# A change to a kernel

A Trainium2 kernel in raw Bass. Each change is traced through the code before it is run; then its result is given, and at the end why.

## The inputs

The reference program's inputs, by name, type and shape:

~~~text
x: float32 [8, 256, 256]
ctx_1024: float32 [8, 120, 256]
mask_BxSxS2_bk1: bool [8, 256, 120]
L0_xattn_Wq: float32 [256, 1024]
L0_xattn_bq: float32 [1024]
L0_xattn_Wk: float32 [256, 1024]
L0_xattn_bk: float32 [1024]
L0_xattn_Wv: float32 [256, 1024]
L0_xattn_bv: float32 [1024]
L0_xattn_Wo: float32 [1024, 256]
L0_xattn_bo: float32 [256]
L0_ffn_Wg: float32 [256, 8]
L0_ffn_W1: float32 [8, 256, 1024]
L0_ffn_b1: float32 [8, 1024]
L0_ffn_W2: float32 [8, 1024, 256]
L0_ffn_b2: float32 [8, 256]
L0_ffn_Ws1: float32 [256, 1024]
L0_ffn_bs1: float32 [1024]
L0_ffn_Ws2: float32 [1024, 256]
L0_ffn_bs2: float32 [256]
~~~

## The kernel

This version passes the check below. Parts that the changes do not touch are left out, as marked.

~~~python
import concourse.bass as bass
from concourse import mybir
from contextlib import ExitStack
F32 = mybir.dt.float32
F32R = mybir.dt.float32r
BF16 = mybir.dt.bfloat16
I32 = mybir.dt.int32
U32 = mybir.dt.uint32
U8 = mybir.dt.uint8
ALU = mybir.AluOpType
ACT = mybir.ActivationFunctionType
AX = mybir.AxisListType
def xattn_moe_kernel(nc, x, ctx_in, mask, wq, bq, wk, bk, wv, bv, wo, bo,
                     wg, w1, b1, w2, b2, ws1, bs1, ws2, bs2, out):
    B, S, C = x.shape
# ... lines 16 to 18 left out
    P = 128
    KC = C // P
    PAIRS = HD // P
    TILES = B * S // P
    GB = 2
    G = B // GB
    GT = TILES // G
    QT = S // P
    GW = GT * P
# ... lines 28 to 31 left out
    NE = wg.shape[1]
    F = w1.shape[2]
    NF = F // P
    TE = TILES * NE
    NBLK = 2 * TILES + NE - 1
# ... lines 37 to 45 stand in the diff
    es = ExitStack()
    with es:
        def sem(name):
            return es.enter_context(nc.semaphore(name))
        def sb(name, shape, dt, stack=es):
# ... lines 51 to 63 stand in the diff
        wq_lo, wq_hi = sb("wq_lo", [P, WCOLS], F32R, w), sb("wq_hi", [P, WCOLS], F32R, w)
        wo_lo, wo_hi = sb("wo_lo", [P, WCOLS], F32R, w), sb("wo_hi", [P, WCOLS], F32R, w)
        w.close()
        wv_raw, _wv = sb("wv_raw", [P, WCOLS], F32), sb("wv_rest", [P, WCOLS], F32)
        wk_raw, _wk = sb("wk_raw", [P, WCOLS], F32), sb("wk_rest", [P, WCOLS], F32)
        wq_raw, w1b1 = sb("wq_raw", [P, WCOLS], F32), sb("w1b1", [P, WCOLS], F32)
        wo_raw, w1b3 = sb("wo_raw", [P, WCOLS], F32), sb("w1b3", [P, WCOLS], F32)
        aT_hi = sb("aT_hi", [P, PAIRS, GW], F32R)
        aT_lo = sb("aT_lo", [P, PAIRS, GW], F32R)
        xT_hi = sb("xT_hi", [P, KC, GW], F32R)
        xT_lo = sb("xT_lo", [P, KC, GW], F32R)
        xg = sb("xg", [P, GT, C], F32)
        bias_t = sb("bias_t", [P, NBIAS], F32)
        brows = sb("brows", [NBIAS, P], F32)
        bo_bc = sb("bo_bc", [P, C], F32)
# ... lines 79 to 85 stand in the diff
        l2 = sb("l2", [2 * NE, GW], F32)
        stats = sb("stats", [P, GT, 6], F32)
        mv = sb("mv", [P, GT, 2], F32)
# ... lines 89 to 102 left out
        ones8 = sb("ones8", [P, NE], F32)
# ... lines 104 to 107 left out
        AHEAD = 8
# ... lines 109 to 111 left out
        w2s = nc.dram_tensor("w2s", (2 * NE * P, NF * C), F32, kind="Internal").ap()
        slots = nc.dram_tensor("slots", (NBLK * P, ROW), F32, kind="Internal").ap()
# ... lines 114 to 123 left out
        qh = sb("qh", [P, 2, GW], F32, a)
# ... lines 125 to 127 left out
        a.close()
        z.close()
        zs = ExitStack()
        zs_front = sb("zs_front", [P, (2 * (G - 1) - 1) * KC * GW], F32, zs)
# ... lines 132 to 144 stand in the diff
        rm = {n: sb("rm_" + n, [P, TILES], F32, am) for n in ("m", "sum", "rs", "m1", "t1", "m2", "t2", "den", "rden", "w1", "w2", "p1", "p2")}
        assign = sb("assign", [P, NE, TILES], BF16, am)
        inc = sb("inc", [P, NE, TILES], F32, am)
        pos = sb("pos", [P, NE, TILES], F32, am)
        falling = sb("falling", [P, NE], F32, am)
# ... lines 150 to 159 stand in the diff
        zm.close()
        ps = ExitStack()
        def pb(name):
            return ps.enter_context(nc.psum_tensor(name, [P, 512], F32))
        bank_q, bank_k, bank_m, bank_o = pb("bank_q"), pb("bank_k"), pb("bank_m"), pb("bank_o")
        bank_s = [pb("bank_s0"), pb("bank_s1")]
# ... lines 166 to 180 stand in the diff
        ctx_v = ctx_in.rearrange("b k c -> k b c")
        out_f = out.rearrange("b s c -> (b s) c")
# ... lines 183 to 185 left out
        PIECES = []
        quarters = lambda t, h: t[:, :].rearrange("p (k n) -> p k n", k=KC)[:, :, h * HALF // 2:(h + 1) * HALF // 2]
        for name, h, part in (("k", 0, 2), ("q", 0, 2), ("v", 0, 1), ("v", 1, 1), ("q", 1, 2), ("k", 1, 2), ("q", 1, 1), ("k", 1, 1)):
            src, homes = {"q": (wq, (wq_raw, wq_lo, wq_hi)), "k": (wk, (wk_raw, wk_lo, wk_hi)), "v": (wv, (wv_raw, wv_lo, wv_hi))}[name]
            width = HALF // part
# ... lines 191 to 197 stand in the diff
        NP = NF * C // CW
        w2_cols = lambda half, c: w2s[(half * NE + c // NP) * P:(half * NE + c // NP + 1) * P, c % NP * CW:(c % NP + 1) * CW]
# ... lines 200 to 202 left out
        b1_all = bias_t[:, 3 * PAIRS + NF:].rearrange("p (e f) -> p e f", e=NE)
        def x_banks(g):
            return bank_q, bank_k if g else bank_o
# ... lines 206 to 209 left out
        def three(o, st, mo, first, last):
            nc.tensor.matmul(o, st(0), mo(0), start=first, stop=False)
            nc.tensor.matmul(o, st(0), mo(1), start=False, stop=False)
            return nc.tensor.matmul(o, st(1), mo(0), start=False, stop=last)
# ... lines 214 to 217 left out
        def wait_normalized(eng, stat):
            for g in range(G):
                if ln1_stat(g) == stat:
                    eng.wait_ge(s["ln1"], GT * (g + 1))
# ... lines 222 to 233 left out
        with nc.Block() as block:
            @block.sync
            def _(sp):
                def load_piece(i):
                    src, raw, _, _ = PIECES[i]
# ... lines 239 to 277 left out
                sp.dma_start(slots.rearrange("(b p) n -> p b n", p=P), padrow[:, :].rearrange("p (a n) -> p a n", a=1)
                             .broadcast_to([P, NBLK, ROW])).then_inc(s["padded"], 16)
                for n in range(N):
# ... lines 281 to 286 left out
                    if n == N - PAIRS:
                        sp.wait_ge(s["vp"], 4 * G)
                        sp.dma_start(cols(wv_raw, F), rows_v(ws1)).then_inc(s["ws1_in"], 16)
                sp.wait_ge(s["qk_k"], N)
# ... lines 291 to 306 stand in the diff
                for part in range(NF // W2_PART):
                    load_expert(0, part)
                sp.wait_ge(s["yp"], G * GT)
                store(3)
                def landed(e, part):
# ... lines 312 to 322 stand in the diff
                sp.wait_ge(s["outst"], 16 * G)
            @block.gpsimd
            def _(pool):
                pool.dma_start(bo_bc[:, :], bo.rearrange("(a n) -> a n", a=1).broadcast_to([P, C])).then_inc(s["bo_in"], 16)
                pool.dma_start(bs2_bc[:, :], bs2.rearrange("(a n) -> a n", a=1).broadcast_to([P, C])).then_inc(s["bs2_in"], 16)
                def rsqrt(stat):
                    pool.wait_ge(s["dv_ag"], stat * GT + GT)
                    nc.gpsimd.tensor_tensor(vareps[:, :], mv[:, :, 1], epst[:, :], ALU.add).then_inc(s["ve"], 1)
# ... lines 331 to 334 left out
                    nc.gpsimd.tensor_tensor(mneg[:, :], mv[:, :, 0], mone[:, :], ALU.mult).then_inc(s["dv_ms"], 1)
                    pool.wait_ge(s["dv_ms"], stat + 1)
                    pool.wait_ge(s["dv_rs"], stat + 1)
                    nc.gpsimd.tensor_tensor(nbias[:, :], mneg[:, :], rstd[:, :], ALU.mult).then_inc(s["dv_nb"], 1)
                def add_row(dst, src, row, done):
                    nc.gpsimd.tensor_tensor(dst, src, row[:, :].rearrange("p (a c) -> p a c", a=1).broadcast_to([P, 2, C]),
                                            ALU.add).then_inc(s[done], 1)
# ... lines 342 to 361 left out
                    nc.gpsimd.tensor_copy(ph[:, c % 2, :], praw[:, c % 2, :]).then_inc(s["p_hi"], 1)
                    pool.wait_ge(s["p_hi"], c + 1)
                    nc.gpsimd.tensor_tensor(pl[:, c % 2, :], praw[:, c % 2, :], ph[:, c % 2, :].bitcast(F32), ALU.subtract).then_inc(s["p_lo"], 1)
# ... lines 365 to 425 left out
                def hidden_lo(n):
                    pool.wait_ge(s["h_hi"], n + 1)
                    nc.gpsimd.tensor_tensor(hT_lo[:, n % NF, :], sh[:, n % 2, :], hT_hi[:, n % NF, :].bitcast(F32),
                                            ALU.subtract).then_inc(s["h_lo_pool"], 1)
# ... lines 430 to 433 left out
                pool.wait_ge(s["placed"], 1)
                pool.wait_ge(s["half"], 2)
                pool.wait_ge(s["padded"], 16)
                for t in range(TILES):
                    for c in range(2):
                        nc.gpsimd.indirect_dma_start(
                            out=slots, out_offset=bass.IndirectOffsetOnAxis(ap=place[:, c, t:t + 1].bitcast(U32), axis=0),
                            in_=xrows[:, t, :], in_offset=None).then_inc(s["scat"], 16)
# ... lines 442 to 457 stand in the diff
                def sums(tile, tiles):
                    for t in tiles:
# ... lines 460 to 467 left out
                def normalize(tile, done, stat, dst, tiles=range(GT)):
                    dve.wait_ge(s["dv_rs"], stat + 1)
                    for t in tiles:
                        nc.vector.tensor_scalar(dst(t), tile(t), mv[:, t, 0:1], rstd[:, t:t + 1],
                                                ALU.subtract, ALU.mult).then_inc(s[done], 1)
                def piece_lo(i):
                    dve.wait_ge(s["w_hi"], i + 1)
                    _, raw, low, high = PIECES[i]
                    nc.vector.tensor_tensor(low, raw, high.bitcast(F32), ALU.subtract).then_inc(s["w_lo"], 1)
                def add_mask(g):
# ... lines 478 to 480 left out
                    nc.vector.tensor_scalar(maskb[:, :, :], masku[:, :, :],
                                            MASKED, None, ALU.mult).then_inc(s["mb"], 1)
# ... lines 483 to 616 left out
                def link(ins):
                    steps[0] += 1
                    ins.then_inc(s["rdve"], 1)
                    dve.wait_ge(s["rdve"], steps[0])
                def over(v, n):
                    return v.rearrange("p (t a) -> p t a", a=1).broadcast_to([P, v.shape[1], n])
# ... lines 623 to 647 left out
                link(nc.vector.tensor_reduce(rm["sum"][:, :], rt["p"][:, :, :], AX.X, ALU.add))
# ... lines 649 to 666 left out
                link(nc.vector.tensor_tensor(rm["w1"][:, :], rm["m1"][:, :], rm["rden"][:, :], ALU.mult))
# ... lines 668 to 671 left out
                def shared_sum(g):
                    for t in range(GT):
# ... lines 674 to 677 left out
                        nc.vector.scalar_tensor_tensor(out=xa, in0=bank_d[t][:, 0:C], scalar=SHARED, in1=xa,
                                                       op0=ALU.mult, op1=ALU.add).then_inc(s["ysum"], 1)
                shared_sum(0)
                dve.wait_ge(s["rpre"], 1)
                pre = bank_m[:, 0:TE].rearrange("p (e t) -> p e t", t=TILES)
                tot = bank_m[:, TE:2 * TE].rearrange("p (e t) -> p e t", t=TILES)
                flat1 = lambda v: v.rearrange("p e t -> p (e t)")
                link(nc.vector.tensor_tensor_scan(flat1(inc[:, :, :]), flat1(reset[:, :, :]), bank_m[:, TE:2 * TE], 0.0, ALU.mult, ALU.add))
# ... lines 686 to 709 stand in the diff
                        if n >= POOL_LO:
# ... lines 711 to 745 stand in the diff
                row = 0
                for v in (bq, bk, bv, bs1):
# ... lines 748 to 752 left out
                def piece_hi(i, part=slice(None)):
                    act.wait_ge(wraw_in[i], 16)
                    nc.scalar.activation(PIECES[i][3][:, part, :], PIECES[i][1][:, part, :], ACT.Copy).then_inc(s["w_hi"], 1)
                def x_turned(g):
                    for k in range(KC):
                        act.wait_ge(s["xt"], g * KC + k + 1)
                        nc.scalar.activation(xT_hi[:, k, :], x_banks(g)[k][:, :], ACT.Copy).then_inc(s["xt_hi"], 1)
                def c_turned(g):
                    act.wait_ge(s["ct"], g + 1)
                    nc.scalar.activation(cT_hi[:, :, :], bank_m[:, 0:KC * GB * SK], ACT.Copy).then_inc(s["ct_hi"], 1)
                def values(g, h):
                    act.wait_ge(s["vp"], 4 * g + 2 * h + 1)
                    nc.scalar.activation(vals[:, 0, h * 512:(h + 1) * 512], (bank_m, bank_t[0])[h][0:SK, :], ACT.Copy).then_inc(s["v_act"], 1)
# ... lines 766 to 779 left out
                def exps(n):
                    for h in range(2):
# ... lines 782 to 784 left out
                        for t in range(GT):
                            st = (slice(None), n % 2, h, slice(t, t + 1))
                            last = nc.scalar.activation(pr[:, n % 2, h, t, :], bank_s[h][:, t * SK:(t + 1) * SK], ACT.Exp,
                                                        bias=nmax[st], accum_out=ssum[st])
# ... lines 789 to 813 left out
                for n in range(N):
# ... lines 815 to 829 left out
                    if n == 0:
# ... lines 831 to 836 left out
                        nc.scalar.activation(wg_hl[:, :, 0:NE], wg_raw[:, :, :], ACT.Copy).then_inc(s["wg_in"], 1)
# ... lines 838 to 852 left out
                    if g + 1 == G and 2 <= p < 6:
                        shared_hi("ws1", wv_raw, wv_hi, p - 2)
                a_hi(N - 2)
# ... lines 856 to 861 stand in the diff
                    if n >= 2:
                        wait_h_lo(act, n - 2)
                    nc.scalar.activation(sh[:, n % 2, :], bank_s[n % 2][:, :], ACT.Silu, bias=bs1c[:, f:f + 1]).then_inc(s["silu"], 1)
                    act.wait_ge(s["silu"], n + 1)
                    if n == 0:
                        act.wait_ge(s["wo_d"], 2 * G)
                    nc.scalar.activation(hT_hi[:, f, :], sh[:, n % 2, :], ACT.Copy).then_inc(s["h_hi"], 1)
# ... lines 869 to 915 stand in the diff
                    pe.wait_ge(s["ln1"], (g + 1) * GT)
                    if g:
# ... lines 918 to 1136 left out
                    nc.tensor.matmul(bank_m[:, TE:2 * TE], onesb[:, :], a_, start=True, stop=True).then_inc(s["rpre"], 1)
# ... lines 1138 to 1154 left out
                for n in range(G * NF):
# ... lines 1156 to 1164 left out
                        logits_turn(G - 1)
                    if n == NF + 1:
                        prefix()
# ... lines 1168 to 1215 stand in the diff
    import numpy as _np
    import concourse.bacc as _bacc
# ... lines 1218 to 1221 left out
    for name in _INS:
        a = _np.ascontiguousarray(inputs[name])
        arrays[f"in_{name}"] = a
        args.append(nc.dram_tensor(f"in_{name}", a.shape, _mybir.dt.from_np(a.dtype), kind="ExternalInput").ap())
# ... lines 1226 to 1230 left out
~~~

## The check

Each version is built for the chip and then run in the instruction-level simulator with its race detector on. The run must end, and the outputs must be finite and agree with the reference within bounds. A version can fail by a data race, a semaphore race, a deadlock, NaN or inf, wrong values, a read of memory that it has not written, or a refusal by the build. The simulator fills memory that was never written with NaN and refuses most reads of bytes that still belong to an earlier tile.

## Change 1, to the kernel above

~~~diff
--- before.py
+++ after.py
@@ -37,9 +37,22 @@
     NOBODY = B * S
     ROW = C + 9
     MASKED = -1e30
-    U = 4
     XU = 16
-    YW = 3
+    YW = 4
+    NW, NN, WR = TILES, NE - 1, 2 * P
+    SEQ = []
+    for w in range(NW):
+        SEQ.append((True, w))
+        if w >= 3 and w % 2:
+            SEQ.append((False, (w - 3) // 2))
+    NS = len(SEQ)
+    assert NS == NW + NN
+    TILE0 = [sum(2 if w else 1 for w, _ in SEQ[:n]) for n in range(NS + 1)]
+    UNIT0 = [sum(4 if w else 2 for w, _ in SEQ[:n]) for n in range(NS + 1)]
+    SLOT_OF = [n for n in range(NS) for _ in range(TILE0[n], TILE0[n + 1])]
+    ROWS = [r for wide, j in SEQ for r in ((2 * j, 2 * j + 1) if wide else (2 * NW + j,))]
+    WIDE_AT = [n for n in range(NS) if SEQ[n][0]]
+    NARROW_AT = [n for n in range(NS) if not SEQ[n][0]]
     WCOLS = KC * HD
     HALF = HD // 2
     NBIAS = 3 * PAIRS + NF + NE * NF
@@ -51,13 +64,15 @@
             return stack.enter_context(nc.sbuf_tensor(name, shape, dt))
         ident = sb("ident", [P, P], F32)
         identb = sb("identb", [P, P], BF16)
-        xall = sb("xall", [P, TILES, C], F32)
+        xl = ExitStack()
+        xall = sb("xall", [P, TILES, C], F32, xl)
+        xl.close()
+        hh_lo = sb("hh_lo", [P, 2, 4, 512], F32R)
         r = ExitStack()
         xrows = sb("xrows", [P, TILES, ROW], F32, r)
         r.close()
-        hh_hi = sb("hh_hi", [P, 2, NF, P], F32R)
-        hh_lo = sb("hh_lo", [P, 2, NF, P], F32R)
-        _xr = sb("xrows_rest", [P, TILES * ROW - 4 * NF * P], F32)
+        hh_hi = sb("hh_hi", [P, 2, 4, 512], F32R)
+        _xr = sb("xrows_rest", [P, TILES * ROW - 2 * 4 * 512], F32)
         w = ExitStack()
         wv_lo, wv_hi = sb("wv_lo", [P, WCOLS], F32R, w), sb("wv_hi", [P, WCOLS], F32R, w)
         wk_lo, wk_hi = sb("wk_lo", [P, WCOLS], F32R, w), sb("wk_hi", [P, WCOLS], F32R, w)
@@ -79,7 +94,7 @@
         bs2_bc = sb("bs2_bc", [P, C], F32)
         padrow = sb("padrow", [P, ROW], F32)
         startsi = sb("startsi", [P, NE], I32)
-        ebi = sb("ebi", [P, 2, NBLK], I32)
+        ebi = sb("ebi", [P, 2, NS], I32)
         lg = sb("lg", [P, TILES, NE], F32)
         wg_raw = sb("wg_raw", [P, KC, NE], F32)
         wg_hl = sb("wg_hl", [P, KC, 2 * NE], F32R)
@@ -132,13 +147,13 @@
         praw = sb("praw", [P, 2, CW], F32, zs)
         zs.close()
         zm = ExitStack()
-        hbT = sb("hbT", [P, 2, NF, P], F32, zm)
+        hbT = sb("hbT", [P, 4, 512], F32, zm)
         b2_bc = sb("b2_bc", [P, NE, C], F32, zm)
-        xsT = sb("xsT", [P, 2, KC, P], F32, zm)
+        xsn = sb("xsn", [P, KC, P], F32, zm)
         yb = sb("yb", [P, 2, C], F32, zm)
         yw = sb("yw", [P, YW, C], F32, zm)
         b1_col = sb("b1_col", [P, 2, NF], F32, zm)
-        zrest = sb("zrest", [P, 2 * (G - 1) * KC * GW - 2 * NF * P - NE * C - 2 * KC * P - (2 + YW) * C - 2 * NF], F32, zm)
+        zrest = sb("zrest", [P, 2 * (G - 1) * KC * GW - 4 * 512 - NE * C - KC * P - (2 + YW) * C - 2 * NF], F32, zm)
         am = ExitStack()
         xs = sb("xs", [P, XU, ROW], F32, am)
         rt = {n: sb("rt_" + n, [P, TILES, NE], F32, am) for n in ("d", "p", "eq", "oh1", "oh2", "p2", "tmp")}
@@ -150,10 +165,11 @@
         blockno = sb("blockno", [P, NBLK], F32, am)
         cnti = sb("cnti", [P, NE], I32, am)
         blocks = sb("blocks", [P, NE], F32, am)
-        ends = sb("ends", [P, NE], F32, am)
-        starts = sb("starts", [P, NE], F32, am)
-        cmpb = sb("cmpb", [P, NBLK, NE - 1], F32, am)
-        ebf = sb("ebf", [P, NBLK], F32, am)
+        rs = {n: sb("rs_" + n, [P, NE], F32, am) for n in ("pairs", "odd", "pairs_in", "odd_in", "fits", "wide", "wide_in", "wide_end", "wide_at",
+                                                           "have", "narrow", "narrow_in", "narrow_at", "rows", "first", "jump")}
+        room = sb("room", [P, 1], F32, am)
+        cmpb = sb("cmpb", [P, NS, NE - 1], F32, am)
+        ebf = sb("ebf", [P, NS], F32, am)
         place = sb("place", [P, 2, TILES], I32, am)
         nop = sb("nop", [P, 1], F32, am)
         am.close()
@@ -166,15 +182,15 @@
         bank_t = [pb("bank_t0"), pb("bank_t1")]
         ps.close()
         bank_d = [bank_q, bank_k, bank_t[0], bank_t[1]]
-        bank_h, bank_x, bank_y = bank_s, bank_o, bank_m
+        bank_u, bank_x, bank_y = bank_s + bank_t, bank_o, [bank_m, bank_q, bank_k]
         names = """pad padded ve brow_in b_t biased bo_in bq_s xg_front xg_in mask_in ctx_in w_hi w_lo w_lo_pool wg_in wg_s bs2_in bs2_s const zeros iot
                    ln1 xbo xt ct xt_hi xt_lo ct_hi ct_lo vp v_act v_dve mb qk_q qk_k q_s k_s
                    sc mx ex rc nrm tp pt pv a_hi a_lo wo_d x2 ln2 dv_st dv_ag dv_rs dv_ms dv_nb
                    ztp z_hi z_lo lg2 l2_s lgt lgc xb2 ws1_in ws2_in ws1_hi ws1_lo ws2_hi ws2_lo hp silu h_hi h_lo_pool h_lo_dve yp half ysum outst
-                   rexp rdve rpre scat placed ebready b2in we_in0 we_in1 we_ready xsT_p xsT_c g1 b1_c hsilu hh_hi_s hh_lo_s p_in0 p_in1 p_hi p_lo p_hi_out p_lo_out g2 yadd yw_s added nopped""".split()
+                   rexp rdve rpre scat placed ebready b2in we_in0 we_in1 we_ready xsT_p xsT_h xsT_l w1_hi w1_lo w1n_in w2n_in g1 b1_c hsilu hh_hi_s hh_lo_s g2w p_in0 p_in1 p_hi p_lo p_hi_out p_lo_out g2 yadd yw_s added nopped""".split()
         s = {n: sem(n) for n in names}
         wraw_in = [sem(f"wraw_in{i}") for i in range(9)]
-        w1_in = [sem(f"w1_in{i}") for i in range(U)]
+        w1_in = [sem(f"w1_in{i}") for i in range(2)]
         xs_in = [sem(f"xs_in{i}") for i in range(XU)]
         x_v = x.rearrange("b (t p) c -> p (b t) c", p=P)
         m_v = mask.rearrange("b (t p) k -> p (b t) k", p=P)
@@ -191,7 +207,21 @@
             PIECES.append((rows_v(src)[:, :, h * width:(h + 1) * width],) + tuple((halves, quarters)[part - 1](t, h) for t in homes))
         PIECES.append((rows_v(wo),) + tuple(t[:, :].rearrange("p (k n) -> p k n", n=C) for t in (wo_raw, wo_lo, wo_hi)))
         cols = lambda t, n: t[:, :].rearrange("p (k n) -> p k n", n=n)
-        w1_home = [t[:, :].rearrange("p (k f) -> p k f", k=KC) for t in (wq_raw, w1b1, wo_raw, w1b3)]
+        w1_raw, w1_low, w1_high = ([cols(t, F) for t in ts] for ts in ((wq_raw, wo_raw), (wq_lo, wo_lo), (wq_hi, wo_hi)))
+        w1n = cols(wv_raw, F)
+        w2n_hi, w2n_lo = cols(wk_hi, C), cols(wk_lo, C)
+        xsT_hi, xsT_lo = (v[:, :, :].rearrange("p k n -> p (k n)").rearrange("p (r k n) -> p r k n", r=2, k=KC) for v in (xT_hi, xT_lo))
+        def load_w1(eng, w):
+            e = eng.value_load(ebi[0:1, 0, w:w + 1], min_val=0, max_val=NE - 1)
+            eng.dma_start(w1_raw[w % 2], w1[bass.ds(e, 1), :, :].rearrange("a (k p) n -> p (a k) n", p=P)).then_inc(w1_in[w % 2], 16)
+        def load_w1n(eng, j):
+            e = eng.value_load(ebi[0:1, 0, NW + j:NW + j + 1], min_val=0, max_val=NE - 1)
+            eng.dma_start(w1n, w1[bass.ds(e, 1), :, :].rearrange("a (k p) n -> p (a k) n", p=P)).then_inc(s["w1n_in"], 16)
+        def load_w2n(eng, j):
+            e = eng.value_load(ebi[0:1, 0, NW + j:NW + j + 1], min_val=0, max_val=NE - 1)
+            for half, home in enumerate((w2n_hi, w2n_lo)):
+                part = w2s[half * NE * P:(half + 1) * NE * P, :].rearrange("(e p) n -> e p n", p=P)
+                eng.dma_start(home.bitcast(F32), part[bass.ds(e, 1), :, :].rearrange("a p (f c) -> p (a f) c", c=C)).then_inc(s["w2n_in"], 16)
         hT_hi, hT_lo = aT_hi, aT_lo
         w2_hi, w2_lo = (v[:, :, :].rearrange("p a n -> p (a n)").rearrange("p (r f c) -> p r f c", r=2, f=NF) for v in (aT_hi, aT_lo))
         ph, pl = zg_hi[:, G - 2, :, :], zg_lo[:, G - 2, :, :]
@@ -291,16 +321,15 @@
                 sp.dma_start(cols(wk_raw, C), rows_v(ws2)).then_inc(s["ws2_in"], 16)
                 store(0)
                 sp.wait_ge(s["ebready"], 1)
-                for i in range(U):
-                    e = sp.value_load(ebi[0:1, 0, i:i + 1], min_val=0, max_val=NE - 1)
-                    sp.dma_start(w1_home[i], w1[bass.ds(e, 1), :, :].rearrange("a (k p) n -> p (a k) n", p=P)).then_inc(w1_in[i], 16)
+                for w in range(2):
+                    load_w1(sp, w)
                 store(1)
                 sp.wait_ge(s["hp"], 3 * NF)
                 sp.dma_start(b2_bc[:, :, :], b2.rearrange("(a e) c -> a e c", a=1).broadcast_to([P, NE, C])).then_inc(s["b2in"], 16)
                 store(2)
                 sp.wait_ge(s["scat"], 2 * TILES * 16)
-                for i in range(AHEAD):
-                    sp.dma_start(xs[:, i, :], slots[i * P:(i + 1) * P, :]).then_inc(xs_in[i], 16)
+                for q in range(AHEAD):
+                    sp.dma_start(xs[:, q, :], slots[ROWS[q] * P:(ROWS[q] + 1) * P, :]).then_inc(xs_in[q], 16)
                 sp.wait_ge(s["half"], G)
                 sp.wait_ge(s["p_hi_out"], 16 * NPIECES)
                 sp.wait_ge(s["p_lo_out"], 16 * NPIECES)
@@ -312,11 +341,14 @@
                     sp.wait_ge(s[("we_in0", "we_in1")[part % 2]], 32 * (e * STEPS // 2 + part // 2 + 1))
                 for e in range(NE):
                     if e >= 2:
-                        sp.wait_ge(s["g2"], 1 + sp.value_load(startsi[0:1, e - 1:e], min_val=0, max_val=NBLK))
+                        sp.wait_ge(s["g2w"], 1 + sp.value_load(startsi[0:1, e - 1:e], min_val=0, max_val=NW))
                     for part in range(STEPS if e else 0):
                         if part >= 2:
                             landed(e, part - 2)
                         load_expert(e, part)
+                    if e == 1:
+                        load_w1n(sp, 0)
+                        load_w2n(sp, 0)
                     for part in (STEPS - 2, STEPS - 1):
                         landed(e, part)
                     sp.sem_inc(s["we_ready"], 1)
@@ -442,16 +474,17 @@
                 nc.gpsimd.memset(nop[:, :], 0.0).then_inc(s["nopped"], 1)
                 last_token = pool.to_reg(B * S - 1)
                 pool.wait_ge(s["outst"], 16 * G)
-                for i in range(NBLK):
-                    pool.wait_ge(s["yw_s"], i + 1)
-                    if i:
-                        pool.wait_ge(s["added"], 16 * i)
-                    pool.wait_ge(s["nopped"], i + 1)
-                    nc.gpsimd.tensor_tensor(nop[:, :], nop[:, :], nop[:, :], ALU.add).then_inc(s["nopped"], 1)
-                    nc.gpsimd.indirect_dma_start(
-                        out=out_f, out_offset=bass.IndirectOffsetOnAxis(ap=xs[:, i % XU, C:C + 1].bitcast(U32), axis=0),
-                        in_=yw[:, i % YW, :], in_offset=None, bounds_check=last_token, oob_is_err=False,
-                        compute_op=ALU.add).then_inc(s["added"], 16)
+                for n in range(NS):
+                    for q in range(TILE0[n], TILE0[n + 1]):
+                        pool.wait_ge(s["yw_s"], q + 1)
+                        if n:
+                            pool.wait_ge(s["added"], 16 * TILE0[n])
+                        pool.wait_ge(s["nopped"], q + 1)
+                        nc.gpsimd.tensor_tensor(nop[:, :], nop[:, :], nop[:, :], ALU.add).then_inc(s["nopped"], 1)
+                        nc.gpsimd.indirect_dma_start(
+                            out=out_f, out_offset=bass.IndirectOffsetOnAxis(ap=xs[:, q % XU, C:C + 1].bitcast(U32), axis=0),
+                            in_=yw[:, q % YW, :], in_offset=None, bounds_check=last_token, oob_is_err=False,
+                            compute_op=ALU.add).then_inc(s["added"], 16)
                 pool.wait_ge(s["added"], 16 * NBLK)
             @block.vector
             def _(dve):
@@ -686,24 +719,56 @@
                 link(nc.vector.tensor_scalar(cnti[:, :], inc[:, :, TILES - 1], float(P - 1), None, ALU.add))
                 link(nc.vector.tensor_scalar(cnti[:, :], cnti[:, :], 7, None, ALU.arith_shift_right))
                 link(nc.vector.tensor_copy(blocks[:, :], cnti[:, :]))
-                link(nc.vector.tensor_tensor_scan(ends[:, :], ones8[:, :], blocks[:, :], 0.0, ALU.mult, ALU.add))
-                link(nc.vector.tensor_tensor(starts[:, :], ends[:, :], blocks[:, :], ALU.subtract))
+                R = {n: v[:, :] for n, v in rs.items()}
+                def running(out, v):
+                    link(nc.vector.tensor_tensor_scan(out, ones8[:, :], v, 0.0, ALU.mult, ALU.add))
+                link(nc.vector.tensor_scalar(cnti[:, :], cnti[:, :], 1, None, ALU.arith_shift_right))
+                link(nc.vector.tensor_copy(R["pairs"], cnti[:, :]))
+                link(nc.vector.scalar_tensor_tensor(out=R["odd"], in0=R["pairs"], scalar=-2.0, in1=blocks[:, :], op0=ALU.mult, op1=ALU.add))
+                running(R["pairs_in"], R["pairs"])
+                running(R["odd_in"], R["odd"])
+                link(nc.vector.tensor_scalar(room[:, :], rs["pairs_in"][:, NE - 1:NE], -1.0, float(NW), ALU.mult, ALU.add))
+                link(nc.vector.tensor_tensor(R["fits"], room[:, :].broadcast_to([P, NE]), R["odd_in"], ALU.is_ge))
+                link(nc.vector.tensor_tensor(R["fits"], R["fits"], R["odd"], ALU.mult))
+                link(nc.vector.tensor_tensor(R["wide"], R["pairs"], R["fits"], ALU.add))
+                running(R["wide_in"], R["wide"])
+                link(nc.vector.tensor_scalar(R["wide_end"], R["wide_in"], float(NW), None, ALU.min))
+                link(nc.vector.tensor_tensor(R["wide_at"], R["wide_in"], R["wide"], ALU.subtract))
+                link(nc.vector.tensor_scalar(R["wide_at"], R["wide_at"], float(NW), None, ALU.min))
+                link(nc.vector.tensor_tensor(R["have"], R["wide_end"], R["wide_at"], ALU.subtract))
+                link(nc.vector.scalar_tensor_tensor(out=R["narrow"], in0=R["have"], scalar=-2.0, in1=blocks[:, :], op0=ALU.mult, op1=ALU.add))
+                link(nc.vector.tensor_scalar(R["narrow"], R["narrow"], 0.0, None, ALU.max))
+                running(R["narrow_in"], R["narrow"])
+                link(nc.vector.tensor_tensor(R["narrow_at"], R["narrow_in"], R["narrow"], ALU.subtract))
+                link(nc.vector.tensor_scalar(R["rows"], R["have"], float(WR), None, ALU.mult))
+                link(nc.vector.tensor_scalar(R["first"], R["wide_at"], float(WR), None, ALU.mult))
+                link(nc.vector.tensor_scalar(R["jump"], R["narrow_at"], float(P), float(NW * WR), ALU.mult, ALU.add))
+                link(nc.vector.tensor_tensor(R["jump"], R["jump"], R["rows"], ALU.subtract))
+                link(nc.vector.tensor_tensor(R["jump"], R["jump"], R["first"], ALU.subtract))
                 link(nc.vector.tensor_tensor(pos[:, :, :], inc[:, :, :], tot, ALU.subtract))
                 link(nc.vector.tensor_tensor(pos[:, :, :], pos[:, :, :], pre, ALU.add))
-                link(nc.vector.scalar_tensor_tensor(out=pos[:, :, :], in0=over(starts[:, :], TILES), scalar=float(P),
-                                                    in1=pos[:, :, :], op0=ALU.mult, op1=ALU.add))
+                link(nc.vector.tensor_tensor(inc[:, :, :], pos[:, :, :], over(R["rows"], TILES), ALU.is_ge))
+                link(nc.vector.tensor_tensor(inc[:, :, :], inc[:, :, :], over(R["jump"], TILES), ALU.mult))
+                link(nc.vector.tensor_tensor(pos[:, :, :], pos[:, :, :], inc[:, :, :], ALU.add))
+                link(nc.vector.tensor_tensor(pos[:, :, :], pos[:, :, :], over(R["first"], TILES), ALU.add))
                 for c in range(2):
                     link(nc.vector.tensor_tensor(rt["tmp"][:, :, :], rt[("oh1", "oh2")[c]][:, :, :],
                                                  pos[:, :, :].rearrange("p e t -> p t e"), ALU.mult))
                     link(nc.vector.tensor_reduce(rm[("p1", "p2")[c]][:, :], rt["tmp"][:, :, :], AX.X, ALU.add))
                     link(nc.vector.tensor_copy(place[:, c, :], rm[("p1", "p2")[c]][:, :]))
-                nc.vector.tensor_copy(startsi[:, :], starts[:, :]).then_inc(s["placed"], 1)
-                link(nc.vector.tensor_tensor(cmpb[:, :, :], over(blockno[:, :], NE - 1),
-                                             starts[:, 1:NE].rearrange("p (a e) -> p a e", a=1).broadcast_to([P, NBLK, NE - 1]), ALU.is_ge))
+                nc.vector.tensor_copy(startsi[:, :], R["wide_at"]).then_inc(s["placed"], 1)
+                for at, size, part in ((R["wide_at"], NW, slice(0, NW)), (R["narrow_at"], NN, slice(NW, NS))):
+                    link(nc.vector.tensor_tensor(cmpb[:, part, :], over(blockno[:, 0:size], NE - 1),
+                                                 at[:, 1:NE].rearrange("p (a e) -> p a e", a=1).broadcast_to([P, size, NE - 1]), ALU.is_ge))
                 link(nc.vector.tensor_reduce(ebf[:, :], cmpb[:, :, :], AX.X, ALU.add))
                 link(nc.vector.tensor_copy(ebi[:, 0, :], ebf[:, :]))
                 dve.wait_ge(s["placed"], 1)
                 nc.vector.tensor_scalar(ebi[:, 1, :], ebi[:, 0, :], 1, None, ALU.bitwise_and).then_inc(s["ebready"], 1)
+                def w1_lo(w):
+                    for k in range(KC):
+                        dve.wait_ge(s["w1_hi"], KC * w + k + 1)
+                        nc.vector.tensor_tensor(w1_low[w % 2][:, k, :], w1_raw[w % 2][:, k, :], w1_high[w % 2][:, k, :].bitcast(F32),
+                                                ALU.subtract).then_inc(s["w1_lo"], 1)
                 for g in range(G):
                     for f in range(NF):
                         n = g * NF + f
@@ -711,35 +776,62 @@
                             hidden_lo(n)
                         if g > 1 and f == 1:
                             shared_sum(g - 1)
+                        if g == G - 1 and f == NF - 1:
+                            w1_lo(0)
                 shared_sum(G - 1)
-                def bias(i):
-                    e = dve.value_load(ebi[0:1, 0, i:i + 1], min_val=0, max_val=NE - 1)
-                    nc.vector.tensor_copy(b1_col[:, i % 2, :], b1_all[:, bass.ds(e, 1), :].rearrange("p a f -> p (a f)")).then_inc(s["b1_c"], 1)
-                def inner_lo(i):
-                    for h in range(2):
-                        q = slice(h * NF // 2, (h + 1) * NF // 2)
-                        dve.wait_ge(s["hh_hi_s"], 2 * i + h + 1)
-                        nc.vector.tensor_tensor(hh_lo[:, i % 2, q, :], hbT[:, i % 2, q, :], hh_hi[:, i % 2, q, :].bitcast(F32),
+                def expert(eng, n):
+                    wide, j = SEQ[n]
+                    at = j if wide else NW + j
+                    return eng.value_load(ebi[0:1, 0, at:at + 1], min_val=0, max_val=NE - 1)
+                def bias(n):
+                    e = expert(dve, n)
+                    nc.vector.tensor_copy(b1_col[:, n % 2, :], b1_all[:, bass.ds(e, 1), :].rearrange("p a f -> p (a f)")).then_inc(s["b1_c"], 1)
+                def rows_lo(n):
+                    if SEQ[n][0]:
+                        dve.wait_ge(s["xsT_h"], n + 1)
+                        nc.vector.tensor_tensor(xsT_lo[:, n % 2, :, :].rearrange("p k n -> p (k n)"), bank_x[:, :],
+                                                xsT_hi[:, n % 2, :, :].bitcast(F32).rearrange("p k n -> p (k n)"), ALU.subtract).then_inc(s["xsT_l"], 1)
+                def inner_lo(n):
+                    for i in range(UNIT0[n], UNIT0[n + 1]):
+                        dve.wait_ge(s["hh_hi_s"], i + 1)
+                        if i == 0:
+                            dve.wait_ge(s["outst"], 16 * G)
+                        u = i - UNIT0[n]
+                        nc.vector.tensor_tensor(hh_lo[:, n % 2, u, :], hbT[:, i % 4, :], hh_hi[:, n % 2, u, :].bitcast(F32),
                                                 ALU.subtract).then_inc(s["hh_lo_s"], 1)
+                def y_out(n):
+                    e = expert(dve, n)
+                    for q in range(TILE0[n], TILE0[n + 1]):
+                        t = q - TILE0[n]
+                        if t == 0:
+                            dve.wait_ge(s["g2"], n + 1)
+                        else:
+                            dve.wait_ge(s["g2w"], 2 + SEQ[n][1])
+                        nc.vector.tensor_tensor(yb[:, q % 2, :], bank_y[q % 3][:, 0:C], b2_bc[:, bass.ds(e, 1), :].rearrange("p a c -> p (a c)"),
+                                                ALU.add).then_inc(s["yadd"], 1)
+                        if q >= YW:
+                            dve.wait_ge(s["added"], 16 * TILE0[SLOT_OF[q - YW] + 1])
+                        dve.wait_ge(s["yadd"], q + 1)
+                        nc.vector.tensor_scalar(yw[:, q % YW, :], yb[:, q % 2, :], xs[:, q % XU, bass.ds(e + (C + 1), 1)], None,
+                                                ALU.mult).then_inc(s["yw_s"], 1)
                 dve.wait_ge(s["ebready"], 1)
                 bias(0)
                 bias(1)
+                rows_lo(0)
+                rows_lo(1)
+                w1_lo(1)
                 inner_lo(0)
                 dve.wait_ge(s["b2in"], 16)
-                for i in range(NBLK):
-                    if i + 1 < NBLK:
-                        inner_lo(i + 1)
-                    if i + 2 < NBLK:
-                        bias(i + 2)
-                    e = dve.value_load(ebi[0:1, 0, i:i + 1], min_val=0, max_val=NE - 1)
-                    dve.wait_ge(s["g2"], i + 2)
-                    nc.vector.tensor_tensor(yb[:, i % 2, :], bank_y[:, 0:C], b2_bc[:, bass.ds(e, 1), :].rearrange("p a c -> p (a c)"),
-                                            ALU.add).then_inc(s["yadd"], 1)
-                    if i >= YW:
-                        dve.wait_ge(s["added"], 16 * (i - YW + 1))
-                    dve.wait_ge(s["yadd"], i + 1)
-                    nc.vector.tensor_scalar(yw[:, i % YW, :], yb[:, i % 2, :], xs[:, i % XU, bass.ds(e + (C + 1), 1)], None,
-                                            ALU.mult).then_inc(s["yw_s"], 1)
+                for n in range(NS):
+                    if n + 1 < NS:
+                        wide, w = SEQ[n + 1]
+                        if wide and w + 1 < NW:
+                            w1_lo(w + 1)
+                        inner_lo(n + 1)
+                    if n + 2 < NS:
+                        rows_lo(n + 2)
+                        bias(n + 2)
+                    y_out(n)
             @block.scalar
             def _(act):
                 act.dma_start(xg[:, 2:, :], x_v[:, 2:GT, :]).then_inc(s["xg_in"], 16)
@@ -856,6 +948,9 @@
                 a_hi(N - 1)
                 for c in range(4):
                     shared_hi("ws2", wk_raw, wk_hi, c)
+                def w1_hi(w, k):
+                    act.wait_ge(w1_in[w % 2], 16 * (w // 2 + 1))
+                    nc.scalar.activation(w1_high[w % 2][:, k, :], w1_raw[w % 2][:, k, :], ACT.Copy).then_inc(s["w1_hi"], 1)
                 for n in range(G * NF):
                     f = n % NF
                     act.wait_ge(s["hp"], n + 1)
@@ -869,47 +964,66 @@
                     if n == 4:
                         for k in range(KC):
                             z_hi(G - 1, k, (bank_q, bank_k)[k])
+                    if n >= G * NF - KC:
+                        w1_hi(0, n - (G * NF - KC))
                     if n == NF - 1:
                         act.wait_ge(s["rdve"], at_exp[0])
                         nc.scalar.activation(rt["p"][:, :, :], rt["d"][:, :, :], ACT.Exp).then_inc(s["rexp"], 1)
                 act.wait_ge(s["ebready"], 1)
-                def load_rows(i):
-                    if i >= XU:
-                        act.wait_ge(s["added"], 16 * (i - XU + 1))
-                    act.dma_start(xs[:, i % XU, :], slots[i * P:(i + 1) * P, :]).then_inc(xs_in[i % XU], 16)
-                def load_w1(i):
-                    if i >= U:
-                        act.wait_ge(s["g1"], 2 * (i - U + 1))
-                    e = act.value_load(ebi[0:1, 0, i:i + 1], min_val=0, max_val=NE - 1)
-                    act.dma_start(w1_home[i % U], w1[bass.ds(e, 1), :, :].rearrange("a (k p) n -> p (a k) n", p=P)).then_inc(w1_in[i % U], 16)
-                def silu(i):
-                    act.wait_ge(s["b1_c"], i + 1)
-                    for h in range(2):
-                        act.wait_ge(s["g1"], 2 * i + h + 1)
-                        for c in range(NF // 2):
-                            f = h * NF // 2 + c
-                            last = nc.scalar.activation(hbT[:, i % 2, f, :], bank_h[h][:, c * P:(c + 1) * P], ACT.Silu,
-                                                        bias=b1_col[:, i % 2, f:f + 1])
+                def load_rows(q):
+                    if q >= XU:
+                        act.wait_ge(s["added"], 16 * TILE0[SLOT_OF[q - XU] + 1])
+                    act.dma_start(xs[:, q % XU, :], slots[ROWS[q] * P:(ROWS[q] + 1) * P, :]).then_inc(xs_in[q % XU], 16)
+                def silu(n):
+                    act.wait_ge(s["b1_c"], n + 1)
+                    width = WR if SEQ[n][0] else P
+                    for i in range(UNIT0[n], UNIT0[n + 1]):
+                        u = i - UNIT0[n]
+                        act.wait_ge(s["g1"], i + 1)
+                        if i >= 4:
+                            act.wait_ge(s["hh_lo_s"], i - 3)
+                        for c in range(512 // width):
+                            f = 512 // width * u + c
+                            q = slice(c * width, (c + 1) * width)
+                            last = nc.scalar.activation(hbT[:, i % 4, q], bank_u[u][:, q], ACT.Silu, bias=b1_col[:, n % 2, f:f + 1])
                         last.then_inc(s["hsilu"], 1)
-                        act.wait_ge(s["hsilu"], 2 * i + h + 1)
-                        q = slice(h * NF // 2, (h + 1) * NF // 2)
-                        nc.scalar.activation(hh_hi[:, i % 2, q, :], hbT[:, i % 2, q, :], ACT.Copy).then_inc(s["hh_hi_s"], 1)
-                def rows_t(i):
-                    act.wait_ge(s["xsT_p"], i + 1)
-                    nc.scalar.activation(xsT[:, i % 2, :, :], bank_x[:, 0:KC * P], ACT.Copy).then_inc(s["xsT_c"], 1)
+                        act.wait_ge(s["hsilu"], i + 1)
+                        nc.scalar.activation(hh_hi[:, n % 2, u, :], hbT[:, i % 4, :], ACT.Copy).then_inc(s["hh_hi_s"], 1)
+                def rows_t(n):
+                    act.wait_ge(s["xsT_p"], n + 1)
+                    if SEQ[n][0]:
+                        nc.scalar.activation(xsT_hi[:, n % 2, :, :].rearrange("p k n -> p (k n)"), bank_x[:, :], ACT.Copy).then_inc(s["xsT_h"], 1)
+                    else:
+                        nc.scalar.activation(xsn[:, :, :], bank_x[:, :].rearrange("p (k n) -> p k n", k=KC)[:, :, 0:P],
+                                             ACT.Copy).then_inc(s["xsT_h"], 1)
+                def next_loads(n):
+                    wide, j = SEQ[n]
+                    act.wait_ge(s["g1"], UNIT0[n + 1])
+                    if wide and j + 2 < NW:
+                        load_w1(act, j + 2)
+                    if not wide and j + 1 < NN:
+                        load_w1n(act, j + 1)
                 rows_t(0)
                 rows_t(1)
+                for k in range(KC):
+                    w1_hi(1, k)
                 silu(0)
-                load_w1(U)
-                for i in range(NBLK):
-                    if i + 1 < NBLK:
-                        silu(i + 1)
-                    if i + 2 < NBLK:
-                        rows_t(i + 2)
-                    if i + U + 1 < NBLK:
-                        load_w1(i + U + 1)
-                    if i + AHEAD < NBLK:
-                        load_rows(i + AHEAD)
+                next_loads(0)
+                for n in range(NS):
+                    if n + 1 < NS:
+                        wide, w = SEQ[n + 1]
+                        if wide and w + 1 < NW:
+                            for k in range(KC):
+                                w1_hi(w + 1, k)
+                        silu(n + 1)
+                        next_loads(n + 1)
+                    if n + 2 < NS:
+                        rows_t(n + 2)
+                    if n and not SEQ[n - 1][0] and SEQ[n - 1][1] + 1 < NN:
+                        act.wait_ge(s["g2"], n)
+                        load_w2n(act, SEQ[n - 1][1] + 1)
+                    for q in range(TILE0[n] + AHEAD, min(TILE0[n + 1] + AHEAD, NBLK)):
+                        load_rows(q)
             @block.tensor
             def _(pe):
                 def turn_rows(g):
@@ -1168,48 +1282,80 @@
                     if n % NF == NF - 1:
                         down(n // NF)
                 pe.wait_ge(s["ebready"], 1)
-                def rows_t(i):
-                    pe.wait_ge(xs_in[i % XU], 16 * (i // XU + 1))
-                    if i:
-                        pe.wait_ge(s["xsT_c"], i)
-                    for k in range(KC):
-                        last = nc.tensor.transpose(bank_x[:, k * P:(k + 1) * P], xs[:, i % XU, k * P:(k + 1) * P], ident[:, :])
+                def rows_t(n):
+                    if n:
+                        pe.wait_ge(s["xsT_h"], n)
+                        pe.wait_ge(s["xsT_l"], sum(wide for wide, _ in SEQ[:n]))
+                    for q in range(TILE0[n], TILE0[n + 1]):
+                        t = q - TILE0[n]
+                        pe.wait_ge(xs_in[q % XU], 16 * (q // XU + 1))
+                        for k in range(KC):
+                            last = nc.tensor.transpose(bank_x[:, k * WR + t * P:k * WR + (t + 1) * P], xs[:, q % XU, k * P:(k + 1) * P], ident[:, :])
                     last.then_inc(s["xsT_p"], 1)
-                def expert_up(i):
-                    pe.wait_ge(w1_in[i % U], 16 * (i // U + 1))
-                    pe.wait_ge(s["xsT_c"], i + 1)
-                    for h in range(2):
-                        if i:
-                            pe.wait_ge(s["hsilu"], 2 * i)
-                        else:
-                            pe.wait_ge(s["silu"], G * NF)
-                        for c in range(NF // 2):
-                            f = h * NF // 2 + c
+                def wait_unit(n, u):
+                    users = [m for m in range(n) if u < UNIT0[m + 1] - UNIT0[m]]
+                    if users:
+                        pe.wait_ge(s["hsilu"], UNIT0[users[-1]] + u + 1)
+                    elif u < 2:
+                        pe.wait_ge(s["silu"], G * NF)
+                    else:
+                        pe.wait_ge(s["ysum"], G * GT)
+                def expert_up(n):
+                    wide, j = SEQ[n]
+                    if wide:
+                        pe.wait_ge(s["w1_lo"], KC * (j + 1))
+                        pe.wait_ge(s["xsT_l"], j + 1)
+                    else:
+                        pe.wait_ge(s["w1n_in"], 16 * (j + 1))
+                        pe.wait_ge(s["xsT_h"], n + 1)
+                    for u in range(UNIT0[n + 1] - UNIT0[n]):
+                        wait_unit(n, u)
+                        for c in range(2 if wide else 4):
                             for k in range(KC):
-                                last = nc.tensor.matmul(bank_h[h][:, c * P:(c + 1) * P], w1_home[i % U][:, k, f * P:(f + 1) * P],
-                                                        xsT[:, i % 2, k, :], start=k == 0, stop=k == KC - 1)
+                                if wide:
+                                    f = 2 * u + c
+                                    last = three(bank_u[u][:, c * WR:(c + 1) * WR], lambda lo: (w1_low if lo else w1_high)[j % 2][:, k, f * P:(f + 1) * P],
+                                                 lambda lo: (xsT_lo if lo else xsT_hi)[:, n % 2, k, :], k == 0, k == KC - 1)
+                                else:
+                                    f = 4 * u + c
+                                    last = nc.tensor.matmul(bank_u[u][:, c * P:(c + 1) * P], w1n[:, k, f * P:(f + 1) * P],
+                                                            xsn[:, k, :], start=k == 0, stop=k == KC - 1)
                         last.then_inc(s["g1"], 1)
-                def expert_down(i):
-                    e = pe.value_load(ebi[0:1, 0, i:i + 1], min_val=0, max_val=NE - 1)
-                    slot = pe.value_load(ebi[0:1, 1, i:i + 1], min_val=0, max_val=1)
-                    pe.wait_ge(s["hh_lo_s"], 2 * (i + 1))
-                    pe.wait_ge(s["we_ready"], e + 1)
-                    if i:
-                        pe.wait_ge(s["yadd"], i)
-                    for f in range(NF):
-                        last = three(bank_y[:, 0:C], lambda lo: (hh_lo if lo else hh_hi)[:, i % 2, f, :],
-                                     lambda lo: (w2_lo if lo else w2_hi)[:, bass.ds(slot, 1), f, :].rearrange("p a c -> p (a c)"), f == 0, f == NF - 1)
-                    last.then_inc(s["g2"], 1)
-                pe.sem_inc(s["g2"], 1)
+                def wait_y(q):
+                    if q >= 3:
+                        pe.wait_ge(s["yadd"], q - 2)
+                def expert_down(n):
+                    wide, j = SEQ[n]
+                    pe.wait_ge(s["hh_lo_s"], UNIT0[n + 1])
+                    if wide:
+                        e = pe.value_load(ebi[0:1, 0, j:j + 1], min_val=0, max_val=NE - 1)
+                        slot = pe.value_load(ebi[0:1, 1, j:j + 1], min_val=0, max_val=1)
+                        pe.wait_ge(s["we_ready"], e + 1)
+                        for t in range(2):
+                            wait_y(TILE0[n] + t)
+                            for f in range(NF):
+                                h = slice(f % 2 * WR + t * P, f % 2 * WR + (t + 1) * P)
+                                last = three(bank_y[(TILE0[n] + t) % 3][:, 0:C], lambda lo: (hh_lo if lo else hh_hi)[:, n % 2, f // 2, h],
+                                             lambda lo: (w2_lo if lo else w2_hi)[:, bass.ds(slot, 1), f, :].rearrange("p a c -> p (a c)"), f == 0, f == NF - 1)
+                            last.then_inc(s[("g2", "g2w")[t]], 1)
+                    else:
+                        pe.wait_ge(s["w2n_in"], 32 * (j + 1))
+                        wait_y(TILE0[n])
+                        for f in range(NF):
+                            h = slice(f % 4 * P, (f % 4 + 1) * P)
+                            last = three(bank_y[TILE0[n] % 3][:, 0:C], lambda lo: (hh_lo if lo else hh_hi)[:, n % 2, f // 4, h],
+                                         lambda lo: (w2n_lo if lo else w2n_hi)[:, f, :], f == 0, f == NF - 1)
+                        last.then_inc(s["g2"], 1)
+                pe.sem_inc(s["g2w"], 1)
                 rows_t(0)
                 rows_t(1)
                 expert_up(0)
-                for i in range(NBLK):
-                    if i + 1 < NBLK:
-                        expert_up(i + 1)
-                    if i + 2 < NBLK:
-                        rows_t(i + 2)
-                    expert_down(i)
+                for n in range(NS):
+                    if n + 1 < NS:
+                        expert_up(n + 1)
+                    if n + 2 < NS:
+                        rows_t(n + 2)
+                    expert_down(n)
 _INS = ['x', 'ctx_1024', 'mask_BxSxS2_bk1'] + ['L0_xattn_' + n for n in ('Wq', 'bq', 'Wk', 'bk', 'Wv', 'bv', 'Wo', 'bo')] \
     + ['L0_ffn_' + n for n in ('Wg', 'W1', 'b1', 'W2', 'b2', 'Ws1', 'bs1', 'Ws2', 'bs2')]
 def kernel(**inputs):
~~~

### Trace

1. Hunks in order.
- Constants: `U` goes, `YW=4`, tables `SEQ`, `TILE0`, `UNIT0`, `SLOT_OF`, `ROWS`.
- SBUF: `hh_lo` [P,2,4,512] now aliases `xall`; `hh_hi` aliases `xrows`; `ebi`, `hbT`, `xsn`, `rs`, `cmpb` are resized, reshaped or new.
- PSUM: `bank_u` = s0,s1,t0,t1; `bank_y` = m,q,k.
- New semaphores: `xsT_h xsT_l w1_hi w1_lo w1n_in w2n_in g2w`.
- Homes: `w1_raw/low/high` in wq/wo; `w1n` in `wv_raw`; `w2n` in `wk_hi/lo`; `xsT_hi/lo` in `xT`.
- sp: expert loads wait on `g2w`; the first narrow loads come at `e == 1`.
- pool: scatter-adds are grouped per slot.
- dve: placement arithmetic, `w1_lo`, `rows_lo`, `inner_lo`, `y_out`.
- act: `w1_hi`, `silu`, `rows_t`, `next_loads`.
- pe: wide (`three`) and narrow paths.

2. Numbers. The old `bank_h[h][:, c*P:(c+1)*P]` with c < NF/2 and the new 4 units of 2 give NF=8. `bank_x` of 512 = KC·WR gives KC=2, C=256. `bank_d` has 4 banks, so GT=4 and GW=512. `store(0..3)` points to G=4, TILES=16. The assert needs NN=7: w=3,5,…,15 gives 7, so NE=8, NS=23, NBLK=39.
SEQ = W0 W1 W2 W3 N0 W4 W5 N1 … W15 N6.
TILE0 = 0,2,4,6,8,9,11,13,14; last 39.
UNIT0 = 0,4,8,12,16,18,22,26,28.

3. Space. Per partition `hh_lo` is 4096 fp32 and `xall` is 16·256 = 4096, so the alias is exact. `xrows` is 16·265 = 4240 = 4096 + 144 rest. `zrest` = 6144−2048−2048−256−1536−16 = 240, positive. The change in `am` is small.

4. Aliases: who last used the bytes?
- `hh_lo` over `xall`: `inner_lo` at i=0 waits `outst` ≥ 16·G, so the stores have landed.
- `hh_hi` over `xrows`: silu(0) waits `g1`, whose matmuls follow `xs_in`, which sp loads after `scat` is full.
- `xsT_hi` over `xT_hi`: `xsT_p` ≥ 1 is raised by transposes behind all earlier matmuls, and matmuls complete in order.
- `w1n`, `w2n`: sp issues them after `wait_ge(s["yp"], G*GT)`, so the shared down is over.
- `w1_hi(0,·)` at n=30,31 writes `wq_hi` after `hp` ≥ 31, long after the q projections. It needs `w1_in[0]`, issued after `ebready`, which dve raises before its shared loop. No cycle arises.

5. Can the blocks overflow the narrow slots? There are 4096 assignments, so blocks ≤ 39. Σpairs ≤ 16, because pairs·256 ≤ count+127 per expert can exceed 16 in sum; `wide_end` clips at NW and the remainder goes to `narrow`. With all 16 wide slots full of pairs, the remainder is ≤ 39−32 = 7. With room r>0, narrow = odd count − r ≤ 7. `jump` sends position ≥ rows to NW·WR + narrow_at·P + (pos − rows), which matches `ROWS` = 2·NW + j. `ebi` for narrow slots counts `narrow_at` ≤ j and gives the owner. The placement is sound.

6. w2 double buffer. `g2w` = 1 + finished wide downs. sp waits 1 + `wide_at[e-1]`, which covers every wide slot of experts ≤ e−2. It is reachable, since those slots need only `we_ready` ≤ e−1. The value is ≤ 17, the final count.

7. w1 ring. `load_w1(j+2)` overwrites `w1_raw[j%2]` after `g1` ≥ UNIT0[n+1]. expert_up waited `w1_lo` ≥ KC(j+1), so the raw readers are done. `w1_hi(w+1)` overwrites high[(w+1)%2], last read by up(w−1). Act passed that `g1` count in an earlier `next_loads`. Deadlock test for n=1: act runs w1_hi(3), loaded in next_loads(1); dve runs w1_lo(3) before inner_lo(2); pe up(2) needs only w1_lo(2), issued at n=0. It closes.

8. `bank_u`. `wait_unit(5,2)`: the users of unit 2 are slots 0–3, so `hsilu` ≥ 12+2+1 = 15, which is the silu of that bank. Within a bank, groups c run in sequence, so a later `start` clears only finished groups. Unit 0,1 at n=0 wait `silu`, units 2,3 wait `ysum`.

9. `hbT[:, i%4]`: act waits `hh_lo_s` ≥ i−3, the reader of unit i−4. `hh_hi[(n+1)%2]` for slot n+1 was last read by down(n−1), which precedes up(n+1) on pe, and silu waits `g1` of up(n+1). `b1_col`: bias(n+2) follows inner_lo(n+1), which is behind silu(n). All ordered.

10. `bank_x`. pe `rows_t(n)` waits `xsT_h` ≥ n and `xsT_l` ≥ wide count before n. dve reads the bank only after `xsT_h`, so act and dve never share it at once. `xsT_hi[n%2]` is rewritten after `xsT_p` ≥ n+1, whose transposes follow up(n−2). `xsn` is single, but narrow slots lie three apart, so up(4) precedes rows_t(7).

11. `bank_y`. `wait_y(q)` waits `yadd` ≥ q−2, the reader of q−3. y_out t=0 waits `g2` ≥ n+1: every slot raises `g2` once and the pre-increment is gone, so the count fits. t=1 waits `g2w` ≥ 2+j. For q=1,2, q and k were `bank_d`; `ysum` was awaited in up(0).

12. `yw` and `xs`. y_out(q) waits `added` ≥ 16·TILE0[SLOT_OF[q−4]+1]. For q=8, slot of 4 is 2, so the wait is 96, a slot boundary. Tile q−4 always lies in an earlier slot, so no cycle. Pool issues slot n only after `added` ≥ 16·TILE0[n], so each awaited value is a full sum that no later DMA can fill.

13. The two scatter-adds of one wide slot. For q=0,1 pool has `if n:` false; for q=2,3 both wait `added` ≥ 32. Nothing makes q=3 wait for q=2. The old code waited `16*i` before every one. Both read-modify-write `out_f` with `compute_op=ALU.add`. The Trainium skill page "DMA: Bandwidth & Descriptors" says an accumulate can lose writes beside another access of the same bytes, and that one queue does not order two DMAs. Both tiles belong to one expert, and a token picks an expert at most once, so the rows are disjoint; pads point at `NOBODY`, beyond `last_token`, and are dropped. The passing code already has 32 unordered indirect scatters into `slots` with disjoint data-dependent rows, which shows the detector tracks the rows actually written for plain scatters. The read side of an accumulate addresses the same rows as its write.

14. w1n/w2n semaphores. `load_w2n(j+1)` follows `g2` ≥ n, the down of narrow slot n−1. `w2n_in` waits at 32(j+1) cover both halves with nothing later in flight. The first loads sit at e=1, before `we_ready` 2, and depend on no expert down, so up(4) is not blocked.

15. Operand legality. `w2n_hi/lo` are views of `wk_hi/lo`, allocated F32R and fed to `three`. sp and act write them by `dma_start(home.bitcast(F32), …)`, fp32 to fp32, so HWDGE sees no cast. How the passing `load_expert` writes `w2_hi` is in left-out lines. The values are pre-split halves from `w2s`. `tensor_scalar(cnti, cnti, 1, arith_shift_right)` has the same form as the shift by 7. `rows_lo` takes one PSUM input. Register use from `value_load` on act is 14+6+6, below the former 35.

16. Same-engine order: `rows_lo(n+2)`, `w1_lo` and `yb` reuse sit behind waits (`yadd`, `w1_hi`). `yb[q%2]` is rewritten by dve after its own earlier read, the former pattern with a changed index.

17. Weighing. No certain fault shows in the printed lines. The riskiest new access is the unordered pair of accumulating scatters into `out_f`; it is closed by per-expert disjoint rows and `pool.wait_ge(s["added"], 16 * TILE0[n])` between slots. The next risks are the `xall`/`hh_lo` alias, closed by `outst`, and a build refusal over the F32R homes. The forecast is a pass, with a race the likeliest failure otherwise.

Verdict before the run: it passes the check (chance of passing: 62 in 100).

### Result

The version passed the check. It also gave the right result on a Trainium2 chip.

## Why change 1 passed

A near version failed with a data race:

~~~text
PsumBankConflict: PSUM bank conflict (core 0): DVE READ(bank_m) and the earlier PE WRITE(bank_m) both use PSUM bank 2, partitions 0-31, and nothing orders them: the earlier instruction is PE instruction #2445 and engine DVE is only synchronized with PE instructions through #2421.
Prior Instruction I-8946 :  PE Matmult out=[dt.float32@bank_m_set+256:[[512, 128], [1, 256]]] in=[dt.float32r@aT_hi_set:R[PE_tmp_8916][[4096, 128], [1, 256]], dt.float32r@hh_lo_set+1920:[[4096, 128], [1, 128]]] start_tensor_calc=False stop_tensor_calc=True tile_size=(128, 128) tile_position=(0, 0)  update:S[g2w]++1
[cut]
~~~

From that version to this one:

~~~diff
--- before.py
+++ after.py
@@ -183,5 +183,5 @@
         ps.close()
         bank_d = [bank_q, bank_k, bank_t[0], bank_t[1]]
-        bank_u, bank_x, bank_y = bank_s + bank_t, bank_o, [bank_m, bank_q]
+        bank_u, bank_x, bank_y = bank_s + bank_t, bank_o, [bank_m, bank_q, bank_k]
         names = """pad padded ve brow_in b_t biased bo_in bq_s xg_front xg_in mask_in ctx_in w_hi w_lo w_lo_pool wg_in wg_s bs2_in bs2_s const zeros iot
                    ln1 xbo xt ct xt_hi xt_lo ct_hi ct_lo vp v_act v_dve mb qk_q qk_k q_s k_s
@@ -808,5 +808,5 @@
                         else:
                             dve.wait_ge(s["g2w"], 2 + SEQ[n][1])
-                        nc.vector.tensor_tensor(yb[:, q % 2, :], bank_y[n % 2][:, t * C:(t + 1) * C], b2_bc[:, bass.ds(e, 1), :].rearrange("p a c -> p (a c)"),
+                        nc.vector.tensor_tensor(yb[:, q % 2, :], bank_y[q % 3][:, 0:C], b2_bc[:, bass.ds(e, 1), :].rearrange("p a c -> p (a c)"),
                                                 ALU.add).then_inc(s["yadd"], 1)
                         if q >= YW:
@@ -1322,9 +1322,10 @@
                                                             xsn[:, k, :], start=k == 0, stop=k == KC - 1)
                         last.then_inc(s["g1"], 1)
+                def wait_y(q):
+                    if q >= 3:
+                        pe.wait_ge(s["yadd"], q - 2)
                 def expert_down(n):
                     wide, j = SEQ[n]
                     pe.wait_ge(s["hh_lo_s"], UNIT0[n + 1])
-                    if n >= 2:
-                        pe.wait_ge(s["yadd"], TILE0[n - 1])
                     if wide:
                         e = pe.value_load(ebi[0:1, 0, j:j + 1], min_val=0, max_val=NE - 1)
@@ -1332,14 +1333,16 @@
                         pe.wait_ge(s["we_ready"], e + 1)
                         for t in range(2):
+                            wait_y(TILE0[n] + t)
                             for f in range(NF):
                                 h = slice(f % 2 * WR + t * P, f % 2 * WR + (t + 1) * P)
-                                last = three(bank_y[n % 2][:, t * C:(t + 1) * C], lambda lo: (hh_lo if lo else hh_hi)[:, n % 2, f // 2, h],
+                                last = three(bank_y[(TILE0[n] + t) % 3][:, 0:C], lambda lo: (hh_lo if lo else hh_hi)[:, n % 2, f // 2, h],
                                              lambda lo: (w2_lo if lo else w2_hi)[:, bass.ds(slot, 1), f, :].rearrange("p a c -> p (a c)"), f == 0, f == NF - 1)
                             last.then_inc(s[("g2", "g2w")[t]], 1)
                     else:
                         pe.wait_ge(s["w2n_in"], 32 * (j + 1))
+                        wait_y(TILE0[n])
                         for f in range(NF):
                             h = slice(f % 4 * P, (f % 4 + 1) * P)
-                            last = three(bank_y[n % 2][:, 0:C], lambda lo: (hh_lo if lo else hh_hi)[:, n % 2, f // 4, h],
+                            last = three(bank_y[TILE0[n] % 3][:, 0:C], lambda lo: (hh_lo if lo else hh_hi)[:, n % 2, f // 4, h],
                                          lambda lo: (w2n_lo if lo else w2n_hi)[:, f, :], f == 0, f == NF - 1)
                         last.then_inc(s["g2"], 1)
~~~

The easiest place to break was the down-projection output of a wide slot. In `y_out`, dve reads tile t=0 after only `dve.wait_ge(s["g2"], n + 1)`, while pe goes on to write tile t=1 without waiting for that read.

The near version put both tiles in one bank, `bank_y[n % 2][:, t * C:(t + 1) * C]`. Its message names a PE write to `bank_m_set+256` that raises `g2w`, with operand `hh_lo_set+1920` = 3·512 + 384, so f=7, t=1. DVE is synchronized through #2421 and the write is #2445. The gap of 24 equals the 8·3 matmuls of the t=1 group. The DVE instruction is cut, but a wait that ends at #2421, the last t=0 matmul, fits the t=0 read of columns 0:256; the t=1 read waits `g2w`, which #2445 itself raises.

The deciding rule comes from the Trainium skill page "PSUM — Partial Sum Buffer", and the message agrees with it: two engines collide on one bank and quadrant even at disjoint columns, so PSUM is guarded by bank, not by address.

This version gives tile q the bank `bank_y[q % 3]`, so t=0 and t=1 never share one. Reuse is closed by `wait_y`: `pe.wait_ge(s["yadd"], q - 2)` covers the read of tile q−3. The kernel before the change had one tile per block and waited `yadd` ≥ i before each write.

The trace in hindsight. The forecast was right. Step 11 came nearest: it checked reuse through `wait_y`, but never tested the t=0 read against the t=1 write, which only the separate banks keep apart. Step 17 ranked the scatters first instead.

Step 5, "Σpairs ≤ 16", is false: with up to 39 blocks the sum can reach 19; the clip at `NW` carries the conclusion. Step 7, "needs only w1_lo(2)", is false: up(2) also waits `xsT_l` ≥ 3 and `hsilu`.

Step 2 inferred shapes. Step 13 (pad rows) and step 15 (`load_expert`) rested on left-out lines; steps 13 and 16 leaned on the passing code. Step 13's "shows the detector tracks the rows actually written" does not follow: the earlier pass would also fit a detector that does not check those writes. The result settles the F32R build doubt and shows no scatter race for these inputs.

To carry over. When a change puts several output tiles in flight per step, check for each PSUM read which bank TensorE may be writing after the awaited increment. Disjoint columns of the same bank and quadrant do not separate the two engines.
